# A change to a kernel

A Trainium2 kernel in raw Bass. Each change is traced through the code before it is run; then its result is given, and at the end why.

## The inputs

From the reference program:

~~~python
kernel_name = 'mk_decoder_postln_d2_seqx_r8_4c7071'
~~~

The reference program's inputs, by name, type and shape:

~~~text
x: float32 [8, 256, 128]
ctx_1024: float32 [8, 512, 128]
mask_BxS2_ff1: float32 [8, 512]
L0_attn_w_qkv: float32 [384, 128]
L0_attn_w_proj: float32 [128, 128]
L0_attn_b_proj: float32 [128]
L0_attn_rel_bias: float32 [257, 16]
L0_xattn_cos: float32 [512, 32]
L0_xattn_sin: float32 [512, 32]
L0_xattn_ln_lat_g: float32 [128]
L0_xattn_ln_lat_b: float32 [128]
L0_xattn_ln_ctx_g: float32 [128]
L0_xattn_ln_ctx_b: float32 [128]
L0_xattn_Wq: float32 [128, 1024]
L0_xattn_Wkv: float32 [128, 2048]
L0_xattn_Wo: float32 [1024, 128]
L0_xattn_bo: float32 [128]
L0_ffn_weight: float32 [128, 128]
L0_ffn_ln_gamma: float32 [128]
L0_ffn_ln_beta: float32 [128]
L1_attn_Wi: float32 [128, 128]
L1_attn_bi: float32 [128]
L1_attn_Ws: float32 [128, 128]
L1_attn_bs: float32 [128]
L1_attn_Wo: float32 [128, 128]
L1_attn_bo: float32 [128]
L1_attn_A: float32 [128, 128]
L1_attn_B: float32 [128, 128]
L1_attn_C: float32 [128, 128]
L1_xattn_wq: float32 [128, 128]
L1_xattn_wk: float32 [128, 128]
L1_xattn_wv: float32 [128, 128]
L1_xattn_ln_gamma: float32 [128]
L1_xattn_ln_beta: float32 [128]
L1_xattn_dense_w: float32 [128, 128]
L1_xattn_dense_b: float32 [128]
L1_ffn_weight: float32 [128, 128]
L1_ffn_bias: float32 [128]
~~~

## The kernel

This version passes the check below. Parts that the changes do not touch are left out, as marked.

~~~python
from collections import namedtuple
from contextlib import ExitStack
import numpy as np
import concourse.bass as bass
from concourse import mybir
F32 = mybir.dt.float32
F32R = mybir.dt.float32r
BF16 = mybir.dt.bfloat16
U32 = mybir.dt.uint32
ALU = mybir.AluOpType
ACT = mybir.ActivationFunctionType
AX_X = mybir.AxisListType.X
B, T, D = 8, 256, 128
S = 512
P = 128
QT = T // P
KB = S // P
NT = B * QT
H = 16
# ... lines 20 to 23 left out
DH = 64
HALF = DH // 2
PAIRS = H // 2
INNER = H * DH
# ... lines 28 to 61 left out
    if job in (D_Q, D_V):
        return 0
    return job
# ... lines 65 to 83 stand in the diff
    def add(key, kind, target, second, fixed=None):
        nonlocal bank
        bank = fixed or (second if second and bank == "p" else "p")
        engine = "dve" if kind[:4] == "keys" else "act"
        done[engine] += 1
        jobs[key] = Job(len(jobs) + 1, bank, last_of_bank.get(bank), (engine, done[engine]), target)
# ... lines 90 to 96 stand in the diff
    first = dict(done)
    for b in range(B):
        for p in range(PAIRS):
            for kind, target in prep_targets(p, b == B - 1).items():
                add((b, p, kind), kind, target, SECOND_BANK[p] if b < B - 1 else "o0")
    return jobs, queries_done, keys_done, done, first
JOB, QUERIES_DONE, KEYS_DONE, ALL_JOBS, FIRST_DONE = number_jobs()
def last_o0_job(b):
    return [j.done for key, j in JOB.items() if len(key) == 3 and key[0] == b and key[1] < 3 and j.bank == "o0"][-1]
LAST_D2_JOB = [j.done for j in JOB.values() if j.bank == "d2"][-1]
# ... lines 107 to 109 left out
Z_FIRST = 512
# ... lines 111 to 121 left out
def n(b, per, k):
    return b * per + k
class Chain:
    def __init__(self, eng, sem):
        self.eng, self.sem, self.k = eng, sem, 0
# ... lines 127 to 132 left out
def decoder(nc, a, out):
    with ExitStack() as ctx:
        def sb(name, shape, dt=F32):
            return ctx.enter_context(nc.sbuf_tensor(name, shape, dt))
        def sem(name):
            return ctx.enter_context(nc.semaphore(name))
# ... lines 139 to 145 left out
        prep_bank = {"p": bank_p, "o0": o0_bank, "d2": bank_d2, "s0": sc[:, 0, :], "s1": sc[:, 1, :], "o": ob}
# ... lines 147 to 155 left out
        w_qkv_t = sb("w_qkv_t", [P, 3 * D])
        w_proj_t = sb("w_proj_t", [P, D])
# ... lines 158 to 164 stand in the diff
        sin_t = sb("sin_t", [P, S])
        w_l1kv = sb("w_l1kv", [P, 2 * D])
# ... lines 167 to 195 left out
        ctx_t = sb("ctx_t", [P, S])
        cn = sb("cn", [P, KB, D])
        cn_raw = ctx_t
        cn_s = sb("cn_s", [P, 2, 2, S], F32R)
# ... lines 200 to 209 left out
        y = sb("y", [P, QT, D])
        lat = sb("lat", [P, QT, D])
# ... lines 212 to 217 stand in the diff
        qh = sb("qh", [P, 2, T])
        v = sb("v", [P, 2, KB, 2 * P])
# ... lines 220 to 225 left out
        mats = km[:, :, :].rearrange("p j t -> p (j t)").rearrange("p (k d) -> p k d", d=D)
        M_WI, M_WS, M_WO, M_A, M_B, M_C, M_FFN0, M_FFN1 = range(8)
# ... lines 228 to 238 left out
        kvm = mats[:, B:2 * B, :]
# ... lines 240 to 247 left out
        one_row = sin_t[0:1, :]
# ... lines 249 to 267 left out
        mats_in = sem("mats_in")
# ... lines 269 to 344 left out
        sin_kept = sem("sin_kept")
# ... lines 346 to 362 left out
        p_full = sem("p_full")
        y_full = sem("y_full")
        y_free = sem("y_free")
        p_free = {"act": sem("p_free_by_act"), "dve": sem("p_free_by_dve")}
        weights_high = sem("weights_high")
        weights_split = sem("weights_split")
        keys_split = sem("keys_split")
# ... lines 370 to 376 left out
        exp0_done = sem("exp0_done")
        rec0_ready = sem("rec0_ready")
# ... lines 379 to 384 stand in the diff
        unit_full = sem("unit_full")
        exp_done = sem("exp_done")
# ... lines 387 to 413 left out
        wkv_nat = prob[:, 0, :, :].rearrange("p k c -> p (k c)")
        wq_nat = prob[:, 1, 0:2, :].rearrange("p k c -> p (k c)")
# ... lines 416 to 419 left out
        def _(sp):
            loads = {rel_in: 0, proj_in: 0, trig_in: 0, first_in: 0, ctx_cols_in: 0, keep_in: 0, split_in: 0, weights_in: 0}
            def load(dst, src, slow=False, signal=weights_in):
                loads[signal] += 1
                sp.dma_start(dst, src, allow_slow_non_contiguous=slow).then_inc(signal, 16)
# ... lines 425 to 429 left out
            sp.dma_start(xb[:, :, :], a["x"][0].rearrange("(k p) d -> p k d", p=P)).then_inc(x_in, 16)
            sp.dma_start(cb[:, :, :], a["ctx_1024"][0].rearrange("(k p) d -> p k d", p=P)).then_inc(ctx_in, 16)
            sp.wait_ge(d_free, 1)
            sp.dma_start(scratch, rel_row).then_inc(scratch_out, 16)
# ... lines 434 to 438 left out
            sp.wait_ge(scratch_out, 16)
            for j in range(G):
                sp.dma_start(bias_mask[:, j:H:G, :], rows(scratch, (1, P), j * SCRATCH, [(G * SCRATCH, G), (1, BAND)])
                             ).then_inc(bias_in[j], 16)
            load(keep[:, :, :], a["mask_BxS2_ff1"].rearrange("b (k p) -> p b k", p=P), slow=True, signal=keep_in)
            load(wkv_nat, a["L0_xattn_Wkv"], signal=split_in)
            load(wq_nat, a["L0_xattn_Wq"], signal=split_in)
# ... lines 446 to 461 left out
            col("L1_xattn_ln_beta", L1_B)
            row("L1_xattn_dense_b", b_dense)
# ... lines 464 to 486 stand in the diff
                sp.dma_start(x4_rows[k - 1:P:H, :, :], x4_of_batch[:, k - 1]).then_inc(x4_rows_in, 16)
            for k in range(1, WINDOWS + 2):
                if k - 1 < WINDOWS:
                    sp.wait_ge(x4_ready, k)
                    sp.dma_start(x4_dram[k - 1], x4[:, k - 1, :]).then_inc(x4_out, 16)
                if k >= 2:
                    w = k - 2
                    sp.wait_ge(att_ready, w + 1)
                    sp.dma_start(att_dram[w], att[:, w, :]).then_inc(att_out, 16)
                    if k == WINDOWS:
                        rows_of_x4(k)
                    sp.wait_ge(att_out, 16 * (w + 1))
                    sp.wait_ge(mixed_in, 16 * w)
                    sp.dma_start(mixed[:, w, :].rearrange("p (i e) -> p i e", e=HD),
# ... lines 501 to 505 left out
            for k, part in enumerate((slice(0, 4), slice(4, 8), slice(8, 12), slice(12, 14), slice(14, 16))):
                if k < 3:
                    sp.wait_ge(out_ready, k + 1)
                else:
                    sp.wait_ge(last_ready, k - 2)
                sp.dma_start(out_rows[:, part, :], f_all[:, part, :]).then_inc(out_done, 16)
            sp.wait_ge(out_done, 16 * 5)
        @block.gpsimd
        def _(pool):
# ... lines 515 to 545 left out
            def scale_and_bias(before):
                scale, bias = act_scale[:, 0, :], act_bias[:, :]
                pool.wait_ge(var_ready, before + 1)
                link(g.tensor_tensor(var_eps[:, 4:8], mv[:, 4:8, 1], epsilons[:, 0, 4:8], ALU.add))
                link(g.tensor_tensor(scale, var_eps[:, 4:8], minus_half[:, 4:8], ALU.pow))
# ... lines 551 to 557 stand in the diff
                    pool.wait_ge(x_in, n(b, 16, 16))
                    if after:
                        pool.wait_ge(x1_ready, b)
# ... lines 561 to 564 left out
                if slot in S_KV_SCALE:
                    half = S_KV_SCALE.index(slot)
                    scale = act_scale[:, 1 + half, :]
                    if half == 0:
                        if b == 0:
                            pool.wait_ge(keep_in, 16)
                            g.tensor_tensor(kv_factor[:, :, :, 1], keep[:, :, :], keep[:, :, :], ALU.mult)
                            g.tensor_copy(keep_pair[:, :, :, 0], keep[:, :, :])
                            link(g.tensor_tensor(keep_pair[:, :, :, 1], keep[:, :, :], keep[:, :, :], ALU.mult))
# ... lines 574 to 579 left out
                    g.tensor_tensor(scale, scale,
                                    kv_factor[:, b, 2 * half:2 * half + 2, :].rearrange("p k t -> p (k t)"),
                                    ALU.mult).then_inc(kv_scale_ready, 1)
                if slot in S_AFFINE:
# ... lines 584 to 587 left out
                    row, op = (l1_g, ALU.mult) if first else (l1_b, ALU.add)
# ... lines 589 to 604 left out
            def split_low(part, low, full, high):
                pool.wait_ge(weights_high, part + 1)
                return g.tensor_tensor(low, full, high.bitcast(F32), ALU.subtract)
            pool.wait_ge(d_full, 2)
            pool.wait_ge(scratch_out, 16)
            g.memset(prob1[:, :, 0:WINDOW], 0.0).then_inc(zeros_ready, 1)
            self_attention(0, S_CTX, 0)
# ... lines 612 to 623 stand in the diff
            rotate(1)
            def rstd_of_f(b):
                rstd_of(0, b, QT, 1e-3, half=1, ready=f_var, done=f_rstd)
            def batch(b, last=False):
                for p in range(PAIRS):
                    pair = n(b, PAIRS, p)
                    def slots(lo, hi):
                        for i in range(lo, hi if not last else lo):
                            self_attention(b + 1, PER_PAIR * p + i, SELF_NORMS * (b + 1))
                    slots(0, 2)
                    pool.wait_ge(clamped, 2 * pair + 1)
                    if pair >= 2:
                        pool.wait_ge(o_full, pair - 1)
                    pp = prob[:, p % 2]
                    first = g.tensor_tensor(psum[:, p % 2, :], pp[:, 0, :], pp[:, 1, :], ALU.add)
                    if pair == B * PAIRS - 1:
# ... lines 640 to 642 left out
                    pool.wait_ge(clamped, 2 * pair + 2)
# ... lines 644 to 646 left out
                    slots(2, 5)
                    if p + 2 < PAIRS or not last:
                        rotate(pair + 2)
                    if p == 0 and b >= 1:
                        rstd_of(b - 1, 0, QT, EPS_LN, ready=y_var_ready, done=y_rstd_ready)
                    slots(5, 6)
# ... lines 653 to 658 left out
            pool.wait_ge(p_free["dve"], ALL_JOBS["dve"])
# ... lines 660 to 672 left out
            def finish_dense(k):
                pool.wait_ge(dense_normed, k + 1)
                link(g.tensor_tensor(mixed[:, k, :], mixed[:, k, :], l1_g[:, :], ALU.mult))
# ... lines 676 to 693 left out
            def affine_of(k, count=4):
# ... lines 695 to 703 left out
                g.tensor_tensor(tail_bias[:, at], tail_bias[:, at], minus_one[:, 0:count], ALU.mult).then_inc(rstd_ready, 1)
# ... lines 705 to 726 left out
        def _(act):
# ... lines 728 to 763 left out
            def self_attention(b, slot, norms):
# ... lines 765 to 794 left out
                if slot == S_CN:
                    by_feature = dict(scale=cols[:, CTX_G:CTX_G + 1], bias=cols[:, CTX_B:CTX_B + 1])
                    evacuate(b, A_CN, cn_raw[:, :], bank_a[:, :], free=False, **by_feature)
                    s.activation(cn_s[:, b % 2, 0, :], bank_a[:, :], ACT.Identity, **by_feature).then_inc(a_free, 1)
            def values(job, half):
                act.wait_ge(p_full, job.full)
                s.activation(v[:, job.target % 2, 2 * half:2 * half + 2, :],
                             prep_bank[job.bank].rearrange("p (k c) -> p k c", k=2),
                             ACT.Identity).then_inc(p_free["act"], 1)
            def queries(job):
                act.wait_ge(p_full, job.full)
                s.activation(qh[:, job.target % 2, :], prep_bank[job.bank][:, 0:T],
                             ACT.Identity).then_inc(p_free["act"], 1)
# ... lines 808 to 827 left out
            s.activation(cn_s[:, 0, 0, :], bank_p[:, :], ACT.Identity, **by_feature).then_inc(cn_kept, 1)
# ... lines 829 to 838 left out
            s.activation(sin_t[:, :], bank_d2[:, :], ACT.Identity, scale=sign[:, 0:1]).then_inc(sin_kept, 1)
# ... lines 840 to 850 left out
            def keep_turned(job, dst, src):
                act.wait_ge(ta_full, job)
                s.activation(dst, src, ACT.Identity).then_inc(ta_free, 1)
# ... lines 854 to 857 left out
            def batch(b, last=False):
                for p in range(PAIRS):
                    pair = n(b, PAIRS, p)
                    def exps(u):
                        act.wait_ge(unit_full, 2 * pair + u + 1)
                        if pair >= 2 and u == 0:
                            act.wait_ge(o_full, pair - 1)
                        s.activation(prob[:, p % 2, 2 * u:2 * u + 2, :].rearrange("p k (h q) -> p h k q", h=2),
                                     sc[:, 0:2, :].rearrange("p h (k q) -> p h k q", k=2), ACT.Exp,
                                     scale=DH ** -0.5).then_inc(exp_done, 1)
                    def slots(lo, hi):
                        for i in range(lo, hi if not last else lo):
                            self_attention(b + 1, PER_PAIR * p + i, SELF_NORMS * (b + 1))
# ... lines 871 to 921 left out
            def apply_affine(k, dst, src, count, ready):
                act.wait_ge(rstd_ready, late_norms + k + 1)
                for i in range(count):
                    at = 4 * (k % 2) + i
                    last = s.activation(dst[:, i, :], src[:, i, :], ACT.Identity, scale=rstd[:, at:at + 1],
# ... lines 927 to 966 left out
        def _(dve):
            chain = Chain(dve, dve_chain)
            link = chain.link
# ... lines 970 to 976 stand in the diff
            w.tensor_copy(rel_row[:, P - 1:P + WINDOW], bank_d[0:H, 0:WINDOW + 1]).then_inc(d_free, 1)
            dve.wait_ge(d_full, 2)
            w.tensor_copy(w_qkv_t[:, :], bank_d2[:, 0:3 * D])
            w.tensor_copy(w_proj_t[:, :], bank_d2[:, 3 * D:4 * D]).then_inc(d_free, 1)
            def prepare_trig():
                dve.wait_ge(trig_in, 16 * 2)
                for t in range(2):
                    last = w.tensor_copy(trig_rep[:, t],
                                         trig_nat[:, t].unsqueeze(2).broadcast_to([P, KB, 4, HALF]))
# ... lines 986 to 998 left out
            def keep_cos():
                dve.wait_ge(trig_full, 1)
                w.tensor_copy(cos_t[:, :], bank_d[:, :]).then_inc(cos_kept, 1)
# ... lines 1002 to 1014 left out
            def normalize(dsts, tiles, half=0):
                for i, (dst, tile) in enumerate(zip(dsts, tiles)):
                    at = 4 * half + i
                    last = w.tensor_scalar(dst, tile, mv[:, at, 0:1], rstd[:, at:at + 1], ALU.subtract, ALU.mult)
# ... lines 1019 to 1043 left out
            def self_attention(b, slot, norms):
# ... lines 1045 to 1049 left out
                if slot == S_Q:
                    bank_ready(b, D_Q)
                    w.tensor_scalar(q0[:, :], bank_d[:, 0:T], HD ** -0.5, None, ALU.mult).then_inc(d_free, 1)
                if slot == S_V:
                    bank_ready(b, D_V)
                    for t in range(QT):
                        last = w.tensor_tensor(vm[:, t],
                                               bank_d2[:, t * D:(t + 1) * D].unsqueeze(1).broadcast_to([P, G, D]),
                                               quad_mask[:, :, :], ALU.mult)
                    last.then_inc(d_free, 1)
                if slot in S_SCORE:
# ... lines 1061 to 1070 left out
                    if at % 2 == 1:
                        dve.wait_ge(d_free, n(b, DVE_JOBS, SETUP_D + D_SCORE + at + 1))
                        w.tensor_scalar(neg_max[:, :, j, :], row_max[:, :, j, :], -1.0, None,
                                        ALU.mult).then_inc(neg_ready, 1)
# ... lines 1075 to 1081 left out
                if slot == S_DIVIDE:
                    dve.wait_ge(o0_full, n(b, 1, 1))
                    dve.wait_ge(a_free, n(b, ACT_JOBS, SETUP_A + A_REC + 1) if b >= 1 else FIRST_REC)
                    w.tensor_tensor(o0[:, :], o0_bank[:, 0:T], rec_t[:, :], ALU.mult).then_inc(o0_ready, 1)
# ... lines 1086 to 1101 left out
                if slot == S_KV_SUM:
                    bank_ready(b, D_KV)
                    w.tensor_copy(kv_sums[:, b, D:D + 2], bank_d[:, D:D + 2])
                    link(w.tensor_tensor(kv_sums[:, b, 0:D], bank_d[:, 0:D], l1_g[:, :], ALU.mult))
                    w.scalar_tensor_tensor(out=kv_sums[:, b, 0:D], in0=l1_b[:, :], scalar=kv_sums[:, b, D + 1:D + 2],
                                           in1=kv_sums[:, b, 0:D], op0=ALU.mult, op1=ALU.add).then_inc(d_free, 1)
# ... lines 1108 to 1111 left out
                if slot == S_CN_LOW:
# ... lines 1113 to 1115 left out
                        dve.wait_ge(a_free, n(b, ACT_JOBS, SETUP_A + A_CN + 1))
                    raw = cn_raw if b >= 1 else cn_raw_first
# ... lines 1118 to 1131 stand in the diff
            def first_score(at):
# ... lines 1133 to 1157 stand in the diff
            dve.wait_ge(ctx_full, 1)
            w.tensor_copy(ctx_t[:, :], bank_p[:, :]).then_inc(ctx_kept, 1)
# ... lines 1160 to 1163 left out
            first_score(7)
            centre_weights()
# ... lines 1166 to 1195 stand in the diff
                bank = ob
                dve.wait_ge(o_full, pair + 1)
                if p == 0 and b >= 1:
                    dve.wait_ge(y_full, b)
                elif pair >= 1:
                    dve.wait_ge(on_ready, pair)
                link(w.reciprocal(o_rec[:, :], bank[:, T:2 * T]))
                w.tensor_tensor(on[:, p, :], bank[:, 0:T], o_rec[:, :], ALU.mult).then_inc(on_ready, 1)
            def add_output(b):
                dve.wait_ge(x1p_ready, b + 1)
                dve.wait_ge(y_full, b + 1)
# ... lines 1207 to 1217 left out
            def round8(dst, src, lev, scale):
                link(w.tensor_scalar(src, src, scale, None, ALU.mult))
                link(w.tensor_scalar(lev.bitcast(U32), src.bitcast(U32), 0x7F800000, None, ALU.bitwise_and))
                link(w.tensor_scalar(lev, lev, FP8_MIN_NORMAL, FP8_ROUND, ALU.max, ALU.mult))
                link(w.tensor_tensor(src, src, lev, ALU.add))
                return w.tensor_tensor(dst, src, lev, ALU.subtract)
# ... lines 1224 to 1235 left out
            def beside_last_batch(p):
# ... lines 1237 to 1242 left out
                if p == 1:
                    dve.wait_ge(mats_in, 16 * 8)
                    w.tensor_reduce(w_top[:, :], mats[:, M_FFN1, :], AX_X, ALU.max, apply_absolute_value=True)
                    w.tensor_reduce(cell(F_SUM), mats[:, M_FFN0, :], AX_X, ALU.add,
                                    apply_absolute_value=True).then_inc(red_ready, 1)
                if p == 3:
                    dve.wait_ge(td_full, 1)
                    w.tensor_reduce(diag2[0:1, 1:2], bank_d[0:1, P:2 * P], AX_X, ALU.max)
                    w.tensor_scalar(cell(BETA), bank_d[:, 0:1], 1.0 / (D * D), None, ALU.mult).then_inc(td_free, 1)
# ... lines 1252 to 1254 left out
                    link(w.tensor_scalar(w_round, mats[:, M_FFN0, :], cell(INV_BETA), ROUND, ALU.mult, ALU.add))
# ... lines 1256 to 1262 left out
                if p == 6:
                    hm = head_mask[:, :].unsqueeze(1).unsqueeze(3).broadcast_to([P, B, H, HD])
                    w.tensor_tensor(kvm.rearrange("p b (h d) -> p b h d", d=HD),
                                    kv_sums[:, 0:B, 0:D].rearrange("p b (h d) -> p b h d", d=HD), hm,
                                    ALU.mult).then_inc(kvm_ready, 1)
# ... lines 1268 to 1273 left out
            def quantize_weights():
                dve.wait_ge(td_free, 3)
                link(w.reciprocal(cell(Q_SCALE + 1), cell(Q_SCALE + 1)))
                link(w.tensor_scalar(cell(Q_SCALE + 1), cell(Q_SCALE + 1), FP8_MAX, None, ALU.mult))
                round8(w8[:, 0, :], mats[:, M_FFN1, :], w8_level, cell(Q_SCALE + 1)).then_inc(w_top_ready, 1)
            def batch(b, last=False):
                for p in range(PAIRS):
                    pair = n(b, PAIRS, p)
                    def clamp(hf):
                        dve.wait_ge(exp_done, 2 * pair + hf + 1)
# ... lines 1284 to 1286 left out
                    def add_last_sums():
                        dve.wait_ge(last_sum_begun, 1)
                        dve.wait_ge(clamped, 2 * pair + 2)
                        link(w.tensor_tensor(psum[:, p % 2, :], psum[:, p % 2, :], prob[:, p % 2, 2, :], ALU.add))
                        w.tensor_tensor(psum[:, p % 2, :], psum[:, p % 2, :], prob[:, p % 2, 3, :],
                                        ALU.add).then_inc(last_sum_ready, 1)
                    def slots(lo, hi):
# ... lines 1294 to 1303 stand in the diff
                        attended(pair - 1)
# ... lines 1305 to 1314 stand in the diff
                    if p == 0 and b >= 1:
                        normalize_output(b - 1)
# ... lines 1317 to 1324 left out
            dve.wait_ge(y_full, B)
# ... lines 1326 to 1345 left out
            w.tensor_scalar(cell(F_SCALE), cell(F_ALL), cell(BETA), 1.0 / QB, ALU.mult, ALU.mult)
            link(w.reciprocal(cell(F_INV), cell(F_ALL)))
            def quantize_f(k):
                part = f_by_half[:, k // 2, 4 * (k % 2):4 * (k % 2) + 4, :]
                link(w.tensor_scalar(part, part, QB, cell(F_INV), ALU.mult, ALU.mult))
                limit = float(np.float32(QB - 1e-5))
                w.tensor_scalar(part, part, -limit, limit, ALU.max, ALU.min).then_inc(f_quantized, 1)
            pre3 = (t4, k_cos[:, :].rearrange("p (t d) -> p t d", d=D))
            def add_product(k):
# ... lines 1355 to 1361 left out
                w.scalar_tensor_tensor(out=pre3[k % 2], in0=bank[:, :].rearrange("p (t d) -> p t d", d=D),
                                       scalar=cell(F_SCALE), in1=x2_by_half[:, half, part, :], op0=ALU.mult,
# ... lines 1364 to 1391 left out
            def rectify_queries(k):
# ... lines 1393 to 1399 left out
                w.tensor_tensor(k_weighed.rearrange("p (i b) -> p i b", b=B), q1_t.rearrange("p (i b) -> p i b", b=B),
                                key_sums, ALU.mult).then_inc(q1_ready, 1)
            def divide_attended(k):
# ... lines 1403 to 1405 left out
                w.tensor_tensor(att[:, k, :].rearrange("p (h e) -> p h e", e=HD),
                                ob[:, 0:P].rearrange("p (h e) -> p h e", e=HD),
                                den[:, :].unsqueeze(2).broadcast_to([P, H, HD]), ALU.mult).then_inc(att_ready, 1)
# ... lines 1409 to 1499 left out
            w.tensor_scalar(cell(Q_SCALE), cell(Q_SCALE), FP8_MAX, None, ALU.mult).then_inc(q_scale_ready, 1)
# ... lines 1501 to 1503 left out
            w.tensor_scalar(cell(Q_INV), cell(Q_INV), -SHIFT, None, ALU.mult).then_inc(td_free, 1)
            def quantize(k):
                part = slice(4 * k, 4 * k + 4)
                lev, low = level[:, part, :], scaled_down[:, part, :]
# ... lines 1508 to 1515 left out
            def add_last(k):
# ... lines 1517 to 1522 left out
                w.scalar_tensor_tensor(out=res, in0=bank_d[:, :].rearrange("p (t d) -> p t d", d=D),
                                       scalar=cell(Q_INV), in1=res, op0=ALU.mult, op1=ALU.add).then_inc(td_free, 1)
# ... lines 1525 to 1553 left out
        def _(pe):
# ... lines 1555 to 1557 left out
            def split_mm(out_ap, a_high, a_low, b_high, b_low, **kw):
                mm(out_ap, a_high, b_low, start=True, stop=False, **kw)
                mm(out_ap, a_low, b_high, start=False, stop=False, **kw)
                return mm(out_ap, a_high, b_high, start=False, stop=True, **kw)
# ... lines 1562 to 1573 left out
            def turn_probs(at, bank):
                for i, (qt, j, kt, g) in enumerate(jobs[at]):
                    h = 4 * g + j
                    src = prob0[:, h, :] if qt == 0 else prob1[:, h, kt * P:(kt + 1) * P]
# ... lines 1578 to 1591 left out
            def self_attention(b, slot):
# ... lines 1593 to 1597 left out
                def weigh_values(t):
                    a_job(A_TURN + t + 1)
                    if t == 0 and b >= 1:
                        engine, count = last_o0_job(b - 1)
                        pe.wait_ge(p_free[engine], count)
# ... lines 1603 to 1621 left out
                if slot == S_V:
                    bank = d_job(D_V)
                    if b == 1:
                        for engine in FIRST_DONE:
                            pe.wait_ge(p_free[engine], FIRST_DONE[engine])
# ... lines 1627 to 1686 left out
            def prep_of(job):
                if job.before is not None:
# ... lines 1689 to 1699 stand in the diff
                c = slice(job.target * 2 * P, (job.target + 1) * 2 * P)
                for k in range(2):
                    kb = slice((2 * half + k) * P, (2 * half + k + 1) * P)
                    last = split_mm(bank[:, k * 2 * P:(k + 1) * 2 * P], cn_s[:, b % 2, 0, kb], cn_s[:, b % 2, 1, kb],
                                    wv_s[:, 0, c], wv_s[:, 1, c], skip_group_check=True)
                last.then_inc(p_full, 1)
            def prep_queries(job, b):
                bank = prep_of(job)
                c = slice(job.target * P, (job.target + 1) * P)
                split_mm(bank[:, 0:T], wq_s[:, 0, c], wq_s[:, 1, c], lat_s[:, b % 2, 0, :],
                         lat_s[:, b % 2, 1, :]).then_inc(p_full, 1)
# ... lines 1711 to 1793 left out
            last.then_inc(a_full, 1)
            first_weigh(TURNS - 1).then_inc(o0_full, 1)
# ... lines 1796 to 1806 stand in the diff
            self_attention(0, S_KV_SUM)
            prep_values(JOB["values 1", 0], 0, 1)
            pe.wait_ge(weights_in, 16 * SETUP_LOADS)
            pe.wait_ge(lat_ready, 1)
            for qt in range(QT):
# ... lines 1812 to 1819 stand in the diff
                pe.wait_ge(on_ready, n(b, PAIRS, PAIRS))
                for p in range(PAIRS):
# ... lines 1822 to 1824 left out
                product.then_inc(y_full, 1)
            def values_of(pair):
                b, q = divmod(pair, PAIRS)
# ... lines 1828 to 1830 left out
                elif pair >= 1:
                    pe.wait_ge(on_ready, pair)
                for kb in range(KB):
                    if kb % 2 == 0:
                        pe.wait_ge(clamped, 2 * pair + kb // 2 + 1)
                    for h in range(2):
                        lo = P * (q % 2) + DH * h
                        mm(o[DH * h:DH * (h + 1), 0:T], v[:, (q // 2) % 2, kb, lo:lo + DH],
                           prob[:, q % 2, kb, T * h:T * (h + 1)], start=(kb == 0), stop=(kb == KB - 1),
                           skip_group_check=True)
            def sum_of(pair):
                q = pair % PAIRS
                if pair + 1 < B * PAIRS:
                    pe.wait_ge(psum_ready, pair + 1)
                else:
                    pe.wait_ge(last_sum_ready, 1)
                for h in range(2):
                    last = mm(ob[DH * h:DH * (h + 1), T:2 * T], ones[:, 0:DH],
# ... lines 1849 to 1868 left out
            def beside_last_batch(p):
                if p == 2:
                    engine, count = LAST_D2_JOB
                    pe.wait_ge(p_free[engine], count)
                if p >= 2:
                    output_of_last(p - 2)
                if p == 1:
                    pe.wait_ge(a_free, SETUP_A + B * ACT_JOBS)
                    pe.wait_ge(mats_in, 16 * 8)
                    for k, m in enumerate((M_A, M_B, M_WO)):
                        last = turn(bank_a[:, k * P:(k + 1) * P], mats[:, m, :])
# ... lines 1880 to 1888 left out
                if p == 4:
                    pe.wait_ge(td_free, 1)
                    mm(bank_d[:, 0:D], mats[:, M_WI, :], b_t, start=True, stop=True, skip_group_check=True)
                    mm(bank_d[:, D:2 * D], mats[:, M_WS, :], a_t, start=True, stop=True, skip_group_check=True)
                    mm(bank_d[:, 2 * D:3 * D], mats[:, M_C, :], wo_t, start=True, stop=True, skip_group_check=True)
                    mm(bank_d[0:1, 3 * D:4 * D], cols[:, BI_COL:BI_COL + 1], b_t, start=True, stop=True,
                       skip_group_check=True).then_inc(td_full, 1)
                if p == 6:
                    pe.wait_ge(td_free, 2)
                    mm(bank_d[:, 0:D], mats[:, M_WS, :], g_t, start=True, stop=True, skip_group_check=True)
# ... lines 1899 to 1905 left out
            def batch(b, last=False):
                for p in range(PAIRS):
                    pair = n(b, PAIRS, p)
                    def unit(u):
                        if u == 0:
                            pe.wait_ge(kr_ready, pair + 1)
                            pe.wait_ge(p_free["act"], QUERIES_DONE[pair])
                        if 2 * pair + u >= 1:
                            pe.wait_ge(exp_done, 2 * pair + u)
                        for k in range(2):
                            kb = 2 * u + k
                            for h in range(2):
                                rows_of = slice(DH * h, DH * (h + 1))
# ... lines 1919 to 1921 left out
                    def slots(lo, hi):
                        for i in range(lo, hi if not last else lo):
                            self_attention(b + 1, PER_PAIR * p + i)
                    def prep(kind, make, *args):
# ... lines 1926 to 1933 stand in the diff
                        if p == PAIRS - 2 and not last:
                            pe.wait_ge(o0_ready, b + 2)
                        if p == 4 and not last:
# ... lines 1937 to 1943 stand in the diff
                        sum_of(pair - 1)
                    slots(1, 2)
                    unit(1)
# ... lines 1947 to 1953 stand in the diff
                        prep("values 1", prep_values, 1)
                        slots(5, 6)
                    else:
                        prep("values 0", prep_values, 0)
                        slots(2, 4)
# ... lines 1959 to 1965 stand in the diff
                        beside_last_batch(p)
            for b in range(0, B - 1):
# ... lines 1968 to 1973 left out
            output_of_last(PAIRS - 1).then_inc(y_full, 1)
            for engine in ALL_JOBS:
                pe.wait_ge(p_free[engine], ALL_JOBS[engine])
# ... lines 1977 to 2011 left out
            def z_third(part, third):
                lo = Z_FIRST + P * part
                for half in range(0, P, HALF_ROWS):
                    of = slice(half, half + HALF_ROWS)
                    bank = cf[of, lo:lo + P]
                    if third == 0:
                        mm(bank, bwi_t[:, of], x3_t[:, lo:lo + P], start=(lo % 512 == 0), stop=False,
                           skip_group_check=True)
                    elif third == 1:
                        mm(bank, aws_t[:, of], x3_t[:, lo - B:lo + P - B], start=False, stop=False,
# ... lines 2022 to 2024 left out
            def step(t):
                pe.wait_ge(h_ready, t)
                for lo in range(0, P, HALF_ROWS):
                    last = mm(cf[lo:lo + HALF_ROWS, t * B:(t + 1) * B], a_t[:, lo:lo + HALF_ROWS],
# ... lines 2029 to 2191 left out
def kernel(**inputs):
# ... lines 2193 to 2198 left out
    for name in _INS:
        arr = _np.ascontiguousarray(inputs[name])
        arrays[f"in_{name}_dram"] = arr
        args[name] = nc.dram_tensor(f"in_{name}_dram", arr.shape, _mybir.dt.from_np(arr.dtype),
                                    kind="ExternalInput").ap()
# ... lines 2204 to 2207 left out
~~~

## The check

Each version is built for the chip and then run in the instruction-level simulator with its race detector on. The run must end, and the outputs must be finite and agree with the reference within bounds. A version can fail by a data race, a semaphore race, a deadlock, NaN or inf, wrong values, a read of memory that it has not written, or a refusal by the build. The simulator fills memory that was never written with NaN and refuses most reads of bytes that still belong to an earlier tile. The race detector takes semaphore waits and drains, with what follows from them, as order. Queue order serves between TensorE's matmuls and transposes, except in the row-tile case below; on another engine it does not order a compute instruction's write after an earlier compute instruction's read, whatever the distance. It also counts as data races, when nothing orders them, two engines on one PSUM bank and 32-partition quadrant, reads included; two matmuls from different row tiles of one tiling mode into one bank and quadrant; and two Pool instructions in which different Q7 cores both read or both write the same 16 partitions, the cores being counted from each operand's start partition. A wait on an engine's compute instruction covers its earlier compute instructions. Most reads of SBUF or PSUM bytes last written under another tensor's name are refused, padding included.

## Change 1, to the kernel above

~~~diff
--- before.py
+++ after.py
@@ -65,19 +65,17 @@
 def prep_targets(p, last):
     target = {}
     if p == PAIRS - 1:
-        return {} if last else {"keys a": 1, "values 0": 0, "values 1": 0, "queries": 0, "keys b": 1}
+        return {} if last else {"keys": 1, "values 0": 0, "values 1": 0, "queries": 0}
     if p + 2 < PAIRS or not last:
-        target["keys a"] = (p + 2) % PAIRS
+        target["keys"] = (p + 2) % PAIRS
     target["queries"] = p + 1
-    if p + 2 < PAIRS or not last:
-        target["keys b"] = (p + 2) % PAIRS
     if p % 2 == 1:
         target["values 0"] = target["values 1"] = (p + 1) // 2
     return target
 Job = namedtuple("Job", "full bank before done target")
-FIRST_JOBS = {("keys a", 0): 0, ("keys b", 0): 0, ("values 0", 0): 0, ("values 1", 0): 0, ("keys a", 1): 1,
-              ("keys b", 1): 1, ("queries", 0): 0}
-FIRST_BANKS = ("p", "d2", "s0", "s1", "o", "p", "s0")
+FIRST_JOBS = {("keys", 0): 0, ("values 0", 0): 0, ("values 1", 0): 0, ("keys", 1): 1, ("queries", 0): 0}
+FIRST_BANKS = ("p", "s0", "s1", "o", "s0")
+SWAPS = 4 * 16
 SECOND_BANK = ("o0", "o0", "o0", None, "d2", "d2", "o0", "o0")
 def number_jobs():
     jobs, queries_done, keys_done, done, bank, last_of_bank = {}, [], [], {"act": 0, "dve": 0}, None, {}
@@ -90,7 +88,7 @@
         last_of_bank[bank] = jobs[key].done
         if kind == "queries":
             queries_done.append(done[engine])
-        if kind == "keys b":
+        if kind == "keys":
             keys_done.append(done[engine])
     for ((kind, k), target), first_bank in zip(FIRST_JOBS.items(), FIRST_BANKS):
         add((kind, k), kind, target, None, first_bank)
@@ -158,7 +156,6 @@
         wq_s = sb("wq_s", [P, 2, INNER], F32R)
         wk_s = sb("wk_s", [P, 2, INNER], F32R)
         wv_s = sb("wv_s", [P, 2, INNER], F32R)
-        wkx_s = sb("wkx_s", [P, 2, INNER], F32R)
         sign = sb("sign", [P, 1])
         wo = sb("wo", [P, PAIRS, D])
         cos_t = sb("cos_t", [P, S])
@@ -212,6 +209,7 @@
         lat_raw = x_t
         lat_s = sb("lat_s", [P, 2, 2, T], F32R)
         k_cos = sb("k_cos", [P, S])
+        k_raw = sb("k_raw", [P, S])
         k_sin = sb("k_sin", [P, S])
         cn_raw_first = k_sin
         kr = sb("kr", [P, 2, S])
@@ -379,6 +377,7 @@
         o0_full = sem("o0_full")
         o0_ready = sem("o0_ready")
         lat_ready = sem("lat_ready")
+        k_swapped = sem("k_swapped")
         kr_ready = sem("kr_ready")
         y_var_ready = sem("y_var_ready")
         y_rstd_ready = sem("y_rstd_ready")
@@ -464,23 +463,44 @@
             row("L1_ffn_bias", b_ffn)
             assert loads == {rel_in: 1, proj_in: 1, trig_in: 2, first_in: FIRST_LOADS, ctx_cols_in: 2, keep_in: 1, split_in: 2,
                              weights_in: SETUP_LOADS}, loads
-            def load_next(b, src):
+            def load_x(b, src):
                 sp.wait_ge(a_free, n(b, ACT_JOBS, SETUP_A + A_X + 1) if b >= 1 else FIRST_X)
                 sp.wait_ge(xbp_ready, n(b, 1, 1))
                 sp.dma_start(xb[:, :, :], a["x"][src].rearrange("(k p) d -> p k d", p=P)).then_inc(x_in, 16)
+            def load_ctx(b, src):
                 if b == 0:
                     sp.wait_ge(ctx_kept, 1)
                 else:
                     sp.wait_ge(a_free, n(b, ACT_JOBS, SETUP_A + A_CTX + 1))
                 sp.wait_ge(cn_ready, n(b, 1, 1))
                 sp.dma_start(cb[:, :, :], a["ctx_1024"][src].rearrange("(k p) d -> p k d", p=P)).then_inc(ctx_in, 16)
-            for b in range(1, B):
-                load_next(b - 1, b)
-            sp.wait_ge(y_full, B - 1)
-            for k, name in ((M_WI, "L1_attn_Wi"), (M_WS, "L1_attn_Ws"), (M_WO, "L1_attn_Wo"), (M_A, "L1_attn_A"),
-                            (M_B, "L1_attn_B"), (M_C, "L1_attn_C"), (M_FFN0, "L0_ffn_weight"),
-                            (M_FFN1, "L1_ffn_weight")):
-                sp.dma_start(mats[:, k, :], a[name]).then_inc(mats_in, 16)
+            def swap_halves(key):
+                sp.wait_ge(p_free["dve"], KEYS_DONE[key])
+                if key >= 1:
+                    sp.wait_ge(kr_ready, key)
+                for lo in range(0, P, HALF):
+                    other = lo + HALF if lo % DH == 0 else lo - HALF
+                    sp.dma_start(k_sin[lo:lo + HALF, :], k_raw[other:other + HALF, :]).then_inc(k_swapped, 16)
+            def load_matrices():
+                sp.wait_ge(y_full, B - 1)
+                for k, name in ((M_WI, "L1_attn_Wi"), (M_WS, "L1_attn_Ws"), (M_WO, "L1_attn_Wo"), (M_A, "L1_attn_A"),
+                                (M_B, "L1_attn_B"), (M_C, "L1_attn_C"), (M_FFN0, "L0_ffn_weight"),
+                                (M_FFN1, "L1_ffn_weight")):
+                    sp.dma_start(mats[:, k, :], a[name]).then_inc(mats_in, 16)
+            load_x(0, 1)
+            load_ctx(0, 1)
+            swap_halves(0)
+            swap_halves(1)
+            for b in range(B):
+                for p in range(PAIRS):
+                    if p == 1 and b + 2 < B:
+                        load_x(b + 1, b + 2)
+                    if p == 4 and b + 2 < B:
+                        load_ctx(b + 1, b + 2)
+                    if p == 1 and b == B - 1:
+                        load_matrices()
+                    if p + 2 < PAIRS or b + 1 < B:
+                        swap_halves(n(b, PAIRS, p) + 2)
             x4_of_batch = x4_dram.rearrange("k (i b) d -> b k i d", b=B)
             def rows_of_x4(k):
                 sp.wait_ge(x4_out, 16 * k)
@@ -551,7 +571,7 @@
                 link(g.tensor_tensor(bias, mv[:, 4:8, 0], scale, ALU.mult))
                 g.tensor_tensor(bias, bias, minus_one[:, :], ALU.mult).then_inc(rstd_ready, 1)
             def rotate(key):
-                pool.wait_ge(p_free["dve"], KEYS_DONE[key])
+                pool.wait_ge(k_swapped, SWAPS * (key + 1))
                 g.tensor_tensor(kr[:, key % 2, :], k_cos[:, :], k_sin[:, :], ALU.add).then_inc(kr_ready, 1)
             def self_attention(b, slot, norms, after=True):
                 if slot == S_X:
@@ -612,12 +632,7 @@
             pool.wait_ge(proj_in, 16)
             self_attention(0, S_X, 0, after=False)
             self_attention(0, S_KV_SCALE[0], 0)
-            swapped = "c (h t d) -> c t h d"
-            split_low(0, wk_s[:, 1, :], wkv_nat[:, 0:INNER], wk_s[:, 0, :])
-            for t in range(2):
-                high, low = (wkx_s[:, k, :].rearrange(swapped, t=2, d=HALF)[:, t] for k in range(2))
-                last = split_low(1, low, wkv_nat[:, 0:INNER].rearrange(swapped, t=2, d=HALF)[:, 1 - t], high)
-            last.then_inc(keys_split, 1)
+            split_low(0, wk_s[:, 1, :], wkv_nat[:, 0:INNER], wk_s[:, 0, :]).then_inc(keys_split, 1)
             self_attention(0, S_KV_SCALE[1], 0)
             for slot in (*S_AFFINE, S_PROJ, S_X1):
                 self_attention(0, slot, 0)
@@ -970,7 +985,7 @@
             w = nc.vector
             for block_row in range(4):
                 lo = HALF * block_row
-                w.memset(sign[lo:lo + HALF, :], 1.0 if block_row % 2 == 1 else -1.0)
+                w.memset(sign[lo:lo + HALF, :], -1.0 if block_row % 2 == 1 else 1.0)
             w.memset(rel_row, MASKED).then_inc(rel_ready, 1)
             dve.wait_ge(rel_ready, 1)
             dve.wait_ge(d_full, 1)
@@ -1118,14 +1133,18 @@
                     w.tensor_tensor(cn_s[:, b % 2, 1, :], raw[:, :], cn_s[:, b % 2, 0, :].bitcast(F32),
                                     ALU.subtract).then_inc(cn_split, 1)
             def keys(job, key, part):
-                dve.wait_ge(p_full, job.full)
                 bank = prep_bank[job.bank][:, :]
-                if part == "a":
+                if part == "cos":
+                    dve.wait_ge(p_full, job.full)
                     if key >= 1:
                         dve.wait_ge(kr_ready, key)
-                    w.tensor_tensor(k_cos[:, :], bank, cos_t[:, :], ALU.mult).then_inc(p_free["dve"], 1)
+                    w.tensor_tensor(k_cos[:, :], bank, cos_t[:, :], ALU.mult)
                 else:
-                    w.tensor_tensor(k_sin[:, :], bank, sin_t[:, :], ALU.mult).then_inc(p_free["dve"], 1)
+                    if key >= 1:
+                        dve.wait_ge(k_swapped, SWAPS * key)
+                    else:
+                        dve.wait_ge(sin_kept, 1)
+                    w.tensor_tensor(k_raw[:, :], bank, sin_t[:, :], ALU.mult).then_inc(p_free["dve"], 1)
             def odd_turn(at):
                 dve.wait_ge(odd_full, at // 2 + 1)
                 w.tensor_copy(pt[:, 1, :], ob[:, :]).then_inc(odd_free, 1)
@@ -1133,25 +1152,21 @@
                 if at % 2 == 0:
                     dve.wait_ge(bias_in[at // 2], 16)
                 self_attention(0, S_SCORE[at], 0)
-            def first_keys(part, key):
-                keys(JOB[f"keys {part}", key], key, part)
-            swapped = "c (h t d) -> c t h d"
+            def first_keys(key):
+                for part in ("cos", "sin"):
+                    keys(JOB["keys", key], key, part)
             def split_high(part):
                 dve.wait_ge(split_in, 16 * 2)
                 if part == 0:
                     last = w.tensor_copy(wk_s[:, 0, :], wkv_nat[:, 0:INNER])
                 if part == 1:
-                    for t in range(2):
-                        last = w.tensor_copy(wkx_s[:, 0, :].rearrange(swapped, t=2, d=HALF)[:, t],
-                                             wkv_nat[:, 0:INNER].rearrange(swapped, t=2, d=HALF)[:, 1 - t])
+                    last = w.tensor_copy(wq_s[:, 0, :], wq_nat)
                 if part == 2:
-                    last = w.tensor_copy(wq_s[:, 0, :], wq_nat)
-                if part == 3:
                     last = w.tensor_copy(wv_s[:, 0, :], wkv_nat[:, INNER:2 * INNER])
                 last.then_inc(weights_high, 1)
             def split_low(part):
                 dve.wait_ge(weights_high, part + 1)
-                full, t = ((wq_nat, wq_s), (wkv_nat[:, INNER:2 * INNER], wv_s))[part - 2]
+                full, t = ((wq_nat, wq_s), (wkv_nat[:, INNER:2 * INNER], wv_s))[part - 1]
                 w.tensor_tensor(t[:, 1, :], full, t[:, 0, :].bitcast(F32), ALU.subtract).then_inc(weights_split, 1)
             for slot in (S_CTX, S_Q, S_V):
                 self_attention(0, slot, 0)
@@ -1166,30 +1181,27 @@
             odd_turn(3)
             measure_kv(0, 0)
             split_high(0)
-            split_high(1)
             odd_turn(5)
             prepare_trig()
             self_attention(0, S_CN_LOW, 0)
-            split_high(2)
+            split_high(1)
             odd_turn(7)
             keep_cos()
             measure_kv(0, 1)
-            split_high(3)
-            split_low(2)
+            split_high(2)
+            split_low(1)
             odd_turn(9)
             invert_sums(0)
             odd_turn(11)
             self_attention(0, S_DIVIDE, 0)
-            split_low(3)
+            split_low(2)
             self_attention(0, S_PROJ, 0)
-            first_keys("a", 0)
+            first_keys(0)
             self_attention(0, S_RELU, 0)
             self_attention(0, S_X1, 0)
-            first_keys("b", 0)
             self_attention(0, S_LATN, 0)
-            first_keys("a", 1)
             self_attention(0, S_LAT, 0)
-            first_keys("b", 1)
+            first_keys(1)
             self_attention(0, S_KV_SUM, 0)
             def attended(pair):
                 b, p = divmod(pair, PAIRS)
@@ -1294,10 +1306,11 @@
                         for i in range(lo, hi if not last else lo):
                             self_attention(b + 1, PER_PAIR * p + i, SELF_NORMS * (b + 1))
                     def keys_job(part):
-                        if (b, p, f"keys {part}") in JOB:
-                            keys(JOB[b, p, f"keys {part}"], pair + 2, part)
-                    keys_job("a")
+                        if (b, p, "keys") in JOB:
+                            keys(JOB[b, p, "keys"], pair + 2, part)
+                    keys_job("cos")
                     clamp(0)
+                    keys_job("sin")
                     slots(0, 1)
                     slots(1, 2)
                     if pair >= 1:
@@ -1305,10 +1318,7 @@
                     clamp(1)
                     if pair == B * PAIRS - 1:
                         add_last_sums()
-                    slots(2, 3)
-                    keys_job("b")
-                    slots(3, 4)
-                    slots(4, 5)
+                    slots(2, 5)
                     if p == 0 and b >= 1:
                         add_output(b - 1)
                     slots(5, 6)
@@ -1689,11 +1699,10 @@
                     engine, count = job.before
                     pe.wait_ge(p_free[engine], count)
                 return prep_bank[job.bank]
-            def prep_keys(job, b, part):
+            def prep_keys(job, b):
                 bank = prep_of(job)
                 c = slice(job.target * P, (job.target + 1) * P)
-                weights = wk_s if part == "a" else wkx_s
-                split_mm(bank[:, :], weights[:, 0, c], weights[:, 1, c], cn_s[:, b % 2, 0, :],
+                split_mm(bank[:, :], wk_s[:, 0, c], wk_s[:, 1, c], cn_s[:, b % 2, 0, :],
                          cn_s[:, b % 2, 1, :]).then_inc(p_full, 1)
             def prep_values(job, b, half):
                 bank = prep_of(job)
@@ -1796,11 +1805,9 @@
             pe.wait_ge(keys_split, 1)
             pe.wait_ge(cn_split, 1)
             pe.wait_ge(kv_free, 2)
-            prep_keys(JOB["keys a", 0], 0, "a")
+            prep_keys(JOB["keys", 0], 0)
             pe.wait_ge(cos_kept, 1)
             self_attention(0, S_PROJ)
-            pe.wait_ge(sin_kept, 1)
-            prep_keys(JOB["keys b", 0], 0, "b")
             pe.wait_ge(weights_split, 2)
             pe.wait_ge(d_free, SETUP_D + D_SCORE + 8)
             prep_values(JOB["values 0", 0], 0, 0)
@@ -1812,8 +1819,7 @@
                 last = turn(bank_a[:, qt * P:(qt + 1) * P], lat[:, qt, :])
             last.then_inc(a_full, 1)
             pe.wait_ge(odd_free, TURNS // 2)
-            prep_keys(JOB["keys a", 1], 0, "a")
-            prep_keys(JOB["keys b", 1], 0, "b")
+            prep_keys(JOB["keys", 1], 0)
             pe.wait_ge(lat_split, 1)
             prep_queries(JOB["queries", 0], 0)
             def output(b):
@@ -1926,8 +1932,8 @@
                         if (b, p, kind) not in JOB:
                             return
                         job = JOB[b, p, kind]
-                        of_next = p == PAIRS - 1 or kind[:4] == "keys" and p == PAIRS - 2
-                        if of_next and kind == "keys a":
+                        of_next = p == PAIRS - 1 or kind == "keys" and p == PAIRS - 2
+                        if of_next and kind == "keys":
                             pe.wait_ge(cn_split, b + 2)
                         if of_next and kind == "queries":
                             pe.wait_ge(lat_split, b + 2)
@@ -1937,7 +1943,7 @@
                             pe.wait_ge(d_free, n(b + 1, DVE_JOBS, SETUP_D + D_PROJ))
                         make(job, b + 1 if of_next else b, *args)
                     unit(0)
-                    prep("keys a", prep_keys, "a")
+                    prep("keys", prep_keys)
                     slots(0, 1)
                     if pair >= 1:
                         values_of(pair - 1)
@@ -1947,7 +1953,6 @@
                     if p < PAIRS - 1:
                         prep("queries", prep_queries)
                         slots(2, 3)
-                        prep("keys b", prep_keys, "b")
                         slots(3, 4)
                         prep("values 0", prep_values, 0)
                         slots(4, 5)
@@ -1959,7 +1964,6 @@
                         prep("values 1", prep_values, 1)
                         slots(4, 6)
                         prep("queries", prep_queries)
-                        prep("keys b", prep_keys, "b")
                     if p == 0 and b >= 1:
                         output(b - 1)
                     if last:
~~~

### Trace

1. The diff, in order.
 - `prep_targets`/`FIRST_JOBS`/`FIRST_BANKS`: "keys a" and "keys b" become one "keys"; `SWAPS = 64`; bank numbering shifts.
 - `keys_done` is keyed on "keys".
 - SBUF: `wkx_s` goes (8 KiB per partition), `k_raw` comes (2 KiB). New semaphore `k_swapped`.
 - SP: `load_next` splits into `load_x`/`load_ctx`; `swap_halves` copies `k_raw` to `k_sin` by four DMAs; loads and swaps are interleaved by pair.
 - Pool: `rotate` waits on `k_swapped`; the `wkx_s` split goes.
 - DVE: `sign` is inverted; `keys` has "cos" and "sin" parts; split parts are renumbered; first and steady order change.
 - PE: one `prep_keys`; the `sin_kept` wait is removed.

2. Is the arithmetic of the rotation kept? `sign` is now +1 on block rows 0 and 2, -1 on 1 and 3. `k_raw[j] = bank[j]*sin_t[j]`. For lo=0, `other`=32, so `k_sin[0:32]` takes rows 32..63, which are -x·sin. For lo=32, `other`=0, so rows 32..63 take +x·sin. lo=64 and 96 do the same with 96 and 64. `trig_rep` broadcasts one HALF four times, so sin is equal in both halves. The result is the usual half rotation, the same as through swapped weights.

3. Job order. PE issues first: keys 0, values 0, values 1, keys 1, queries, with banks p, s0, s1, o, s0, as in `FIRST_JOBS`. In a batch for p<7: keys, queries, values 0, values 1; `prep_targets` inserts in that order. For p=7: keys, values 0, values 1, queries; it matches. `KEYS_DONE` has 1, 2 first, then one each, 64 in all, and DVE increments `p_free["dve"]` once per key, on the sin part. `swap_halves` runs keys 0, 1, then 2..63 (b=7 stops at p=5). The counts agree.

4. Bank numbering. Batch 0: p0 p,o0; p1 p,o0,p,o0; p2 p,o0; p3 all p; p4 d2,p; p5 d2,p,d2,p; p6 o0,p; p7 o0,p,o0,p. Batch 1 starts o0,p, and keys keep o0 in p0..p2.
 - Does `last_o0_job` cover all of p<3? For b≥1 it is keys of p2 on DVE; earlier o0 jobs are chained by `job.before`. It is issued at the start of p2, no later than before. Covered.
 - p6 keys on o0 wait `o0_ready >= b + 2`, as "keys a" there did. p4 keys on d2 wait for `d_free`.
 - `LAST_D2_JOB` is values 0 of p5 in batch 6 and exists.

5. Does removing `pe.wait_ge(sin_kept, 1)` leave ScalarE's read of `bank_d2` unordered? No first job uses d2 now. PE's batch starts with `kr_ready >= 1`, which follows `rotate(0)`, `swap_halves(0)`, DVE's sin part of key 0, and its `sin_kept` wait. Every printed d2 write lies after it, and S_V of b=1 also waits `FIRST_DONE`. It closes.

6. `k_raw`: written by DVE key n. SP waits `p_free["dve"] >= KEYS_DONE[n]` before reading. DVE writes key n+1 only after `k_swapped >= 64*(n+1)`, when all four DMAs have landed. Key 0 has no earlier reader. Closed.

7. `k_sin`: the DMAs of key n wait `kr_ready >= n`, so Pool has read key n-1. Pool reads after 64*(n+1). For key 0 the bytes held `cn_raw_first`; DVE's S_CN_LOW read precedes `first_keys(0)` on DVE and the `p_free` wait covers it. Four disjoint 32-row destinations.

8. `k_cos` has no increment of its own. The sin instruction's increment covers it, and Pool comes through SP and the DMAs. The next write waits `kr_ready >= key`. Closed.

9. Could increments of two keys meet one `k_swapped` wait? The Trainium skill's DMA page warns that two DMAs sharing a semaphore can fill each other's count. Here key n+1 is issued after `kr_ready >= n + 1`, hence after all 64 of key n; every wait is on the full group of four. It closes.

10. PSUM life of a keys bank: both parts read before the one `p_free`. In p3 queries also use p, so PE waits for DVE's sin, which follows `clamp(0)`, which needs `exp_done` of unit 0, issued earlier on PE. No cycle. The o bank of key 1 is next written by `values_of(0)`, in pair 1 after `unit(0)` waits `kr_ready >= 2`.

11. Does the SP order deadlock? `swap_halves(0)` stands behind `load_x(0, 1)` and `load_ctx(0, 1)`: FIRST_X, `xbp_ready` 1, `ctx_kept`, `cn_ready` 1. These belong to setup work that appears to precede the keys; Pool's S_X is ahead of the S_AFFINE, S_PROJ, S_X1 loop. `rotate(0)` lies in left-out lines, so its exact place is not shown.

12. Steady state, b=0. At p=1 SP waits for batch 1's A_X and xbp before key 3. Pool's `rotate(3)` is at p=1 after `slots(2, 5)`, and DVE's cos at p=2 needs `kr_ready >= 4`. So S_X must lie in the first 11 or so of 48 slots. The slot numbers are left out; x feeds Q and V, the head of the attention chain, which fits. At p=4 SP waits `cn_ready` before key 6; DVE at p=5 needs `kr_ready >= 7`, so cn must be made by the slots of p=4. PE needs `cn_split` at p=6, and d2's `D_PROJ` wait places the scores before p4. Nothing printed closes a cycle.

13. The last trip: b=7, p=1, `load_matrices` waits `y_full >= 7`, given by `output(6)` at p=0. Keys 59..63 follow; DVE at p=2 needs key 59, after that wait. No cycle.

14. Weights: `weights_high` rises over wk, wq, wv; `split_low(1)` waits 2, `split_low(2)` waits 3, Pool waits 1; `weights_split` reaches 2. First sin waits `sin_kept` before S_RELU; ScalarE's sin evacuation depends on PE's trig turn, already ahead of S_PROJ in the old order, so it should arrive.

15. Operands: DMA is SBUF to SBUF, fp32, no cast, 2 KiB rows, dim 0 partitions. DVE reads one PSUM and one SBUF input. Space falls by 6 KiB.

16. The riskiest access is the DMA into `k_sin`, closed by `sp.wait_ge(kr_ready, key)` and Pool's 64*(key+1). The remaining doubt is SP's load waits at p=1 and p=4 against unseen slot numbers. A pass is forecast.

Verdict before the run: it passes the check (chance of passing: 82 in 100).

### Result

The version passed the check. It also gave the right result on a Trainium2 chip.

## Why change 1 passed

A near version deadlocked:

~~~text
DeadlockException: Deadlock detected!
simulate(): machine quiescent with 14 timeline(s) still parked — deadlock:
  Core 0: SP waits for DVE, DVE waits for SP.
  Core 0: SP is stuck at I-491 (EventSemaphore, just before kernel.py:483): p_free_by_dve (Sem202) is 60 and must be >= 61. DVE I-6112 (TensorTensor, kernel.py:1144) would add 1, but comes 5 instructions after I-6104, where DVE is stuck; 3 more instructions would add to it.
  Core 0: DVE is stuck at I-6104 (TensorReduce, kernel.py:1254): mats_in (Sem100) is 0 and must be >= 128. SP I-515 (DMACopy, kernel.py:500) would add 16, but comes 20 instructions after I-491, where SP is stuck; 7 more instructions would add to it.
[cut]
~~~

From that version to this one:

~~~diff
--- before.py
+++ after.py
@@ -482,4 +482,10 @@
                     other = lo + HALF if lo % DH == 0 else lo - HALF
                     sp.dma_start(k_sin[lo:lo + HALF, :], k_raw[other:other + HALF, :]).then_inc(k_swapped, 16)
+            def load_matrices():
+                sp.wait_ge(y_full, B - 1)
+                for k, name in ((M_WI, "L1_attn_Wi"), (M_WS, "L1_attn_Ws"), (M_WO, "L1_attn_Wo"), (M_A, "L1_attn_A"),
+                                (M_B, "L1_attn_B"), (M_C, "L1_attn_C"), (M_FFN0, "L0_ffn_weight"),
+                                (M_FFN1, "L1_ffn_weight")):
+                    sp.dma_start(mats[:, k, :], a[name]).then_inc(mats_in, 16)
             load_x(0, 1)
             load_ctx(0, 1)
@@ -492,11 +498,8 @@
                     if p == 4 and b + 2 < B:
                         load_ctx(b + 1, b + 2)
+                    if p == 1 and b == B - 1:
+                        load_matrices()
                     if p + 2 < PAIRS or b + 1 < B:
                         swap_halves(n(b, PAIRS, p) + 2)
-            sp.wait_ge(y_full, B - 1)
-            for k, name in ((M_WI, "L1_attn_Wi"), (M_WS, "L1_attn_Ws"), (M_WO, "L1_attn_Wo"), (M_A, "L1_attn_A"),
-                            (M_B, "L1_attn_B"), (M_C, "L1_attn_C"), (M_FFN0, "L0_ffn_weight"),
-                            (M_FFN1, "L1_ffn_weight")):
-                sp.dma_start(mats[:, k, :], a[name]).then_inc(mats_in, 16)
             x4_of_batch = x4_dram.rearrange("k (i b) d -> b k i d", b=B)
             def rows_of_x4(k):
~~~

The change puts the key rotation through SP: DVE writes `k_raw`, SP copies it to `k_sin`, and later keys wait for that copy. SP therefore sits inside a loop with DVE in every pair, and any other wait on its queue can close a cycle. The easiest break is the last batch. DVE's `beside_last_batch(p)` at `p == 1` holds `dve.wait_ge(mats_in, 16 * 8)`, while SP still owes swaps for later keys, each behind `sp.wait_ge(p_free["dve"], KEYS_DONE[key])`.

This version calls `load_matrices()` under `if p == 1 and b == B - 1`, ahead of that trip's `swap_halves`. Its own wait, `y_full >= B - 1`, is met by `output(6)` at p = 0 of the last batch.

The near version issued the eight loads after the whole loop. Its message shows the cycle: SP stuck on `p_free_by_dve`, 60 where 61 is needed, and DVE stuck at I-6104 on `mats_in`, 0 where 128 is needed. DVE I-6112, which would bring 61, stands behind I-6104; SP I-515, which would load a matrix, stands behind I-491. `KEYS_DONE[60]` is 61, so SP was at the swap of key 60, issued at p = 2.

The trace in hindsight. Step 13 decided it: it placed `load_matrices` at p = 1 of the last batch and found `y_full >= 7` met at p = 0. It did not quote DVE's `mats_in` wait at p == 1, the other half of the near version's cycle.

Step 4's list is true, "p4 d2,p; p5 d2,p,d2,p" included. By `fixed or (second if second and bank == "p" else "p")`, p3 ends on p, so p4 is d2,p and p5 follows so; those hold. 

Step 5's S_V claim and step 10's p3 claim agree with the code. Steps 11, 12 and 14 rested on left-out lines: `rotate(0)`'s place, the slot numbers and the first sine turn. The pass settles those three for the simulator, and the chip run gave the right result.

To carry over. When a change puts a queue's DMAs into a per-iteration loop with another engine, check every other load on that queue against the point where that engine first waits for it, above all in the last trips, where one-off loads begin.
